# A change to a kernel

A Trainium2 kernel in Tile for eight cores. Each change is traced through the code before it is run; then its result is given, and at the end why.

## The inputs

From the reference program:

~~~python
kernel_name = 'mk_hybrid_d1_jaxref_r8_488964'
~~~

The reference program's inputs, by name, type and shape, before any split over the cores:

~~~text
L0_attn_a_x: bfloat16 [8, 256, 128]
L0_attn_a_Wq: bfloat16 [128, 128]
L0_attn_a_Wk: bfloat16 [128, 128]
L0_attn_a_Wv: bfloat16 [128, 128]
L0_attn_a_Wo: bfloat16 [128, 128]
L0_attn_a_bo: bfloat16 [128]
L0_attn_b_Wqkv: bfloat16 [384, 128]
L0_attn_b_bqkv: bfloat16 [384]
L0_attn_b_Wo: bfloat16 [128, 128]
L0_attn_b_bo: bfloat16 [128]
L0_ffn_router_w: bfloat16 [16, 128]
L0_ffn_bias: bfloat16 [16]
L0_ffn_gate_w: bfloat16 [16, 128, 128]
L0_ffn_up_w: bfloat16 [16, 128, 128]
L0_ffn_down_w: bfloat16 [16, 128, 128]
L0_ffn_sh_gate_w: bfloat16 [128, 256]
L0_ffn_sh_up_w: bfloat16 [128, 256]
L0_ffn_sh_down_w: bfloat16 [256, 128]
~~~

## The kernel

This version passes the check below.

~~~python
import numpy as np
import concourse.bass as bass
import concourse.tile as tile
from concourse import mybir
from concourse.kernels.custom_comms.mesh import tile_mesh_allgather_device
F32 = mybir.dt.float32
BF = mybir.dt.bfloat16
HF = mybir.dt.float16
ALU = mybir.AluOpType
ACT = mybir.ActivationFunctionType
AX = mybir.AxisListType
ET = mybir.EngineType
EXPS = "natural_log_exp_and_others"
SILUS = "silu_and_others"
ATT_ORDER = (
    "pk:2 pq:3 k2v q2a k1a p1_8:4|p1_11:5 k3a rr8 p1_9:6|p1_10:7 q0a rr9 pv:4 q1a rr11 q3a p1_6:6 k0a "
    "rr10 p1_4:3|p1_7:5 vba rr4 mt20:2 ma20w p1_3:4|p1_2:7 rr7 p1_5:3|p2_11:2 rr5 ex11 p2_8:5 ex8 rr6 "
    "p2_10:2|p2_9:3 ex10 rr2 mt10:5 ex9 p1_1:6 ma10w av10 p1_0:2 rr3 p2_7:7|p2_5:5 ex7 rr1 av9 p1_12:3 "
    "p2_4:4 ex5 rr0 p1_14:7 p2_6:6 ex4 p1_13:5 rr12 mt00:2 ex6 p1_15:4 ma00w av11 av5 rr13 p2_1:3|p2_0:6 "
    "ex1 rr14 mt30:2 p2_2:5 ex0 ma30h p2_3:3 rr15 av6 ex2 av7 av0 p2_13:7 ex3 mt31:2 av4 ex13 p2_12:6 "
    "ma31h ex12 p2_15:4|p2_14:5 av2 ex15 av3 av13 av1 ex14 av15 av8 av12 av14 "
).split()
WARM1 = 256
WARM2 = 256
LAST_DOWN = 6
MOE_ORDER = (
    "pl:1 h3:2 tanh h8:3 sc s2 h7:4 silu3 prA h5:5 prB red silu7 h2:6 mx1 h1:7 mx0 sk1 silu8 u7:1 sk0 e1 "
    "u2:2 e0 wv1 silu2 u5:4 wv0 tt7 h0:3 silu1 h4:6 rec silu0 u8:1 c41 c40 tt2 silu4 pcT:7 u0:3 cT tt8 "
    "h6:6 silu5 cbm7:2,7 tt0 u3:1 cb7 u1:5 tt5 silu6 cbm1:3,2 g27p cb8 tt1 u6:6 u4:4 cb2 tt3 g28p "
    "cbm5:7,5 cb1 tt4 cbm3:2,1 cb5 d7 g22v g21p cb6 d0 tt6 d2 cb3 d8 g25v cb4 g26p g23v d1 d5 g24v d3 d4 "
    "d6 "
).split()
def input_shard_spec():
    return {"L0_attn_a_x": (("core_a", "core_b", "hbm"), None, None)}
def _consts():
    import ml_dtypes
    p = np.arange(128)
    ident = np.eye(128, dtype=np.float32)
    causal = (np.arange(64)[None, :] >= (p % 64)[:, None]).astype(np.float32)
    blk = np.zeros((128, 16, 9), np.float32)
    blk[p, p // 8, :] = 1.0
    sel = (np.arange(16)[None, :] == (p % 32)[:, None]).astype(np.float32)
    hm = (((p // 8) % 4)[:, None] == np.arange(4)[None, :]).astype(np.float32)
    er = ((p % 32)[:, None] == (8 * ((np.arange(4) + 1) % 4))[None, :]).astype(np.float32)
    bfc = np.concatenate([ident, causal, blk.reshape(128, 144), sel], axis=1).astype(ml_dtypes.bfloat16)
    fc = np.concatenate([hm, hm / np.sqrt(8.0), er], axis=1).astype(np.float32)
    return bfc, fc
def kernel(tc, ins, outs):
    nc = tc.nc
    out = outs[0]
    V, S, G, T = nc.vector, nc.scalar, nc.gpsimd, nc.tensor
    bfc_np, fc_np = _consts()
    bfc_d = nc.inline_tensor(bfc_np, name="bfc")
    fc_d = nc.inline_tensor(fc_np, name="fcst")
    with tc.sbuf_pool(name="w", bufs=1) as wp, tc.sbuf_pool(name="act", bufs=1) as ap, tc.sbuf_pool(
        name="roll", bufs=4
    ) as rp, tc.psum_pool(name="ps", bufs=1) as pp:
        every = wp.tile([128, 8, 256], BF, name="every")
        res = pp.tile([128, 512], F32, tag="res", name="res")
        def bank(i, name, dt=F32):
            return pp.tile([128, 512 if dt == F32 else 1024], dt, tag=f"b{i}", name=name)
        dma = nc.sync.dma_start
        x0 = wp.tile([128, 2, 128], BF, name="x0")
        dma(x0[:], ins["L0_attn_a_x"][0].rearrange("(p c) d -> p c d", c=2))
        wa = wp.tile([128, 4, 128], BF, name="wa")
        bfc = wp.tile([128, 352], BF, name="bfc_s")
        dma(bfc[:], bfc_d[:])
        for i, k in ((1, "Wk"), (0, "Wq"), (2, "Wv"), (3, "Wo")):
            dma(wa[:, i, :], ins["L0_attn_a_" + k][:, :])
        ident = bfc[:, 0:128]
        causal = bfc[:, 128:192]
        blk = bfc[:, 192:336]
        sel = bfc[:, 336:352]
        fcst = wp.tile([128, 12], F32, name="fcst_s")
        dma(fcst[:], fc_d[:])
        hm = fcst[:, 0:4]
        hms = fcst[:, 4:8]
        er = fcst[:, 8:12]
        bo = wp.tile([1, 2, 128], BF, name="bo_s")
        dma(bo[:, 0, :], ins["L0_attn_a_bo"][:].unsqueeze(0))
        rw = wp.tile([16, 128], BF, name="rw")
        dma(rw[:], ins["L0_ffn_router_w"][:, :])
        rb = wp.tile([128, 16], BF, name="rb")
        dma(rb[:], ins["L0_ffn_bias"][:].unsqueeze(0).to_broadcast([128, 16]))
        gw = wp.tile([128, 18, 128], BF, name="gw")
        uw = wp.tile([128, 18, 128], BF, name="uw")
        dw = wp.tile([128, 18, 128], BF, name="dw")
        for t, k in ((gw, "sh_gate_w"), (uw, "sh_up_w")):
            dma(t[:, 0:2, :].rearrange("p e f -> p (e f)"), ins["L0_ffn_" + k][:, :])
        dma(dw[:, 0:2, :], ins["L0_ffn_sh_down_w"].rearrange("(e d) f -> d e f", e=2))
        wb = wp.tile([128, 4, 128], BF, name="wb")
        bqb = wp.tile([128, 4], BF, name="bqb")
        def experts(hf):
            for t, k in ((gw, "gate_w"), (uw, "up_w"), (dw, "down_w")):
                dma(t[:, 2 + 8 * hf : 10 + 8 * hf, :], ins["L0_ffn_" + k][8 * hf : 8 * hf + 8].rearrange("e d f -> d e f"))
        experts(0)
        wqkv = ins["L0_attn_b_Wqkv"].rearrange("(h c d) i -> c h d i", h=16, c=3, d=8)
        bqkv = ins["L0_attn_b_bqkv"].rearrange("(h c d) -> c h d", h=16, c=3, d=8)
        for c in range(3):
            dma(wb[:, c, :], wqkv[c])
            dma(bqb[:, c : c + 1], bqkv[c].unsqueeze(2))
        dma(wb[:, 3, :], ins["L0_attn_b_Wo"][:, :])
        experts(1)
        dma(bo[:, 1, :], ins["L0_attn_b_bo"][:].unsqueeze(0))
        with tc.manual_schedule(engines={ET.PE, ET.Activation, ET.DVE, ET.Pool}):
            S.preload_act_table_set(EXPS)
            zer = wp.tile([128, 256], HF, name="zer")
            G.memset(zer[:], 0.0)
            eps = wp.tile([128, 1], F32, name="eps")
            G.memset(eps[:], 1e-5)
            one1 = wp.tile([1, 128], BF, name="one1")
            G.memset(one1[:], 1.0)
            va = wp.tile([128, 2, 16, 9], HF, name="va")
            G.memset(va[:], 1.0)
            identh = wp.tile([128, 128], HF, name="identh")
            vb = wp.tile([128, 2, 16, 9], HF, name="vb")
            Mj = [wp.tile([128, 2, 128], HF, name=f"M{j}") for j in range(4)]
            rt = {}
            junk = {}
            def warm_bank(i):
                junk[0] = bank(i, "junk")
            def warm(n, w=256):
                for _ in range(n):
                    T.matmul(junk[0][:, 0:w], zer[:, 0:128], zer[:, 0:w], start=True, stop=True, skip_group_check=True)
            def late_memsets():
                G.memset(vb[:], 1.0)
                for j in range(4):
                    G.memset(Mj[j][:], 0.0)
                for tag in "bd":
                    rt[tag] = dict(
                        gs=ap.tile([128, 2, 8], F32, name="gs" + tag),
                        c4=ap.tile([128, 2, 4, 32], HF, name="c4" + tag),
                        sm=ap.tile([128, 2, 17], F32, name="smk" + tag),
                        sc=ap.tile([128, 2, 17], F32, name="sc" + tag),
                    )
                    G.memset(rt[tag]["gs"][:], -1e30)
                    G.memset(rt[tag]["c4"][:], 0.0)
                    G.memset(rt[tag]["sm"][:], 1e30)
                    G.memset(rt[tag]["sc"][:], 2e-20)
            def layernorm(x, tag, banks, jb, natural=False, mid=None, post=None, fill=(0, 0, 0)):
                st = ap.tile([128, 2, 6], F32, name="st" + tag)
                mv = ap.tile([128, 2, 2], F32, name="mv" + tag)
                rs = ap.tile([128, 2], F32, name="rs" + tag)
                xc = ap.tile([128, 2, 128], HF, name="xc" + tag)
                xn = ap.tile([128, 2, 128], HF, name="xn" + tag)
                xT = ap.tile([128, 256], HF, name="xT" + tag)
                warm_bank(jb)
                for c in range(2):
                    V.bn_stats(st[:, c, :], x[c])
                for c in range(2):
                    V.bn_aggr(mv[:, c, :], st[:, c, :])
                S.activation(rs[:], mv[:, :, 1], ACT.Ln, bias=eps[:])
                S.activation(rs[:], rs[:], ACT.Exp, scale=-0.5)
                if post is not None:
                    post()
                for c in range(2):
                    V.tensor_scalar(xc[:, c, :], x[c], mv[:, c, 0:1], None, op0=ALU.subtract)
                if mid is not None:
                    mid()
                warm(fill[0])
                pt = [bank(banks[c], f"xt{c}", HF) for c in range(2)]
                for c in range(2):
                    V.tensor_scalar(xn[:, c, :], xc[:, c, :], rs[:, c : c + 1], None, op0=ALU.mult)
                    T.transpose(pt[c][:, 0:128], xn[:, c, :], identh[:])
                    warm(fill[1 + c])
                for c in range(2):
                    dst = xT[:].rearrange("p (t c) -> p c t", c=2)[:, c, :] if natural else xT[:, c * 128 : c * 128 + 128]
                    V.tensor_copy(dst, pt[c][:, 0:128])
                return xT
            resc = [res[:, 0:128], res[:, 128:256]]
            waT = wp.tile([128, 512], BF, name="waT")
            warm_bank(7)
            warm(8)
            pw = bank(1, "pw", BF)
            def wa_t(i):
                T.transpose(pw[:, i * 128 : i * 128 + 128], wa[:, i, :], ident)
            def a_mid():
                G.tensor_copy(identh[:], ident)
                wa_t(1)
                wa_t(0)
                S.copy(waT[:, 0:256], pw[:, 0:256])
            xT = layernorm([x0[:, 0, :], x0[:, 1, :]], "a", (2, 3), 7, natural=True, mid=a_mid, fill=(2, 0, 1))
            wa_t(2)
            T.matmul(res[:, 0:256], ident, x0[:].rearrange("p c d -> p (c d)"), start=True, stop=False, skip_group_check=True)
            S.copy(waT[:, 256:384], pw[:, 256:384])
            pk, pq, pvv = bank(4, "pk"), bank(5, "pq"), bank(6, "pv")
            T.matmul(pk[:, 0:256], waT[:, 128:256], xT[:], start=True, stop=True)
            T.matmul(pq[:, 0:256], waT[:, 0:128], xT[:], start=True, stop=True)
            for c in range(2):
                T.matmul(pvv[:, c * 128 : c * 128 + 128], xT[:, c * 128 : c * 128 + 128], waT[:, 256:384], start=True, stop=True)
            wa_t(3)
            T.matmul(
                res[:, 0:256].rearrange("p (c d) -> p c d", c=2),
                one1[:],
                bo[:, 0:1, :].to_broadcast([1, 2, 128]),
                start=False,
                stop=False,
                skip_group_check=True,
            )
            warm(4)
            rk = ap.tile([128, 256], HF, name="rk")
            ek = ap.tile([128, 256], HF, name="ek")
            mq = ap.tile([128, 256], HF, name="mq")
            eq = ap.tile([128, 256], HF, name="eq")
            kT = ap.tile([128, 256], HF, name="kTa")
            qT = ap.tile([128, 256], HF, name="qTa")
            ktok = ap.tile([128, 2, 128], HF, name="ktok")
            km = ap.tile([128, 4, 256], HF, name="km")
            S.activation(rk[:], pk[:, 0:256], ACT.Relu, scale=-1.0)
            V.tensor_scalar(mq[:], pq[:, 0:256], 0.0, None, op0=ALU.min)
            S.activation(ek[:], rk[:], ACT.Exp, scale=-1.0)
            S.activation(eq[:], mq[:], ACT.Exp)
            V.scalar_tensor_tensor(kT[:], pk[:, 0:256], 0.0, ek[:], op0=ALU.max, op1=ALU.add)
            V.scalar_tensor_tensor(qT[:], pq[:, 0:256], 0.0, eq[:], op0=ALU.max, op1=ALU.add)
            S.copy(waT[:, 384:512], pw[:, 384:512])
            S.activation(km[:, 3, :], kT[:], ACT.Identity, scale=hm[:, 3:4])
            for j in range(3):
                V.tensor_scalar(km[:, j, :], kT[:], hm[:, j : j + 1], None, op0=ALU.mult)
            pkt = bank(2, "pkt", HF)
            for c in range(2):
                T.transpose(pkt[:, c * 128 : c * 128 + 128], kT[:, c * 128 : c * 128 + 128], identh[:])
            warm(2)
            S.copy(ktok[:].rearrange("p c d -> p (c d)"), pkt[:, 0:256])
            S.copy(va[:, :, :, 0:8], pvv[:, 0:256].rearrange("p (c h d) -> p c h d", c=2, d=8))
            sbt = (3, 4, 5, 1)
            sbanks = [bank(sbt[b], f"sb{b}") for b in range(4)]
            sm = [ap.tile([128, 8, 64], HF, name=f"sm{b}") for b in range(4)]
            def scores(c):
                for j in (0, 1, 3, 2):
                    for par in range(2):
                        t0 = c * 128 + par * 64
                        for b in (3, 0, 2, 1):
                            T.matmul(
                                sbanks[b][64 * par : 64 * par + 64, (c * 4 + j) * 64 : (c * 4 + j) * 64 + 64],
                                km[32 * b : 32 * b + 32, j, t0 : t0 + 64],
                                qT[32 * b : 32 * b + 32, t0 : t0 + 64],
                                start=True,
                                stop=True,
                            )
            scores(0)
            pst = bank(6, "pst")
            va2 = va[:].rearrange("p c h e -> p c (h e)")
            T.matmul(pst[:, 0:144], ktok[0:64, 0, :], va2[0:64, 0, :], start=True, stop=True)
            T.matmul(pst[:, 144:288], ktok[:, 0, :], va2[:, 0, :], start=True, stop=True)
            T.matmul(pst[:, 288:432], ktok[:, 0, :], va2[:, 0, :], start=True, stop=False)
            T.matmul(pst[:, 288:432], ktok[0:64, 1, :], va2[0:64, 1, :], start=False, stop=True)
            scores(1)
            stt = ap.tile([128, 3, 144], HF, name="stt")
            smr = ap.tile([128, 4, 8, 64], HF, name="smr")
            cm4 = causal.unsqueeze(1).to_broadcast([128, 4, 64])
            def sbv(b, c):
                return sbanks[b][:, c * 256 : c * 256 + 256].rearrange("p (j e) -> p j e", j=4)
            def sbcopy(b, c):
                S.copy(smr[:, b, 4 * c : 4 * c + 4, :], sbv(b, c))
            def mask(eng, b, c, raw):
                src = smr[:, b, 4 * c : 4 * c + 4, :] if raw else sbv(b, c)
                eng.tensor_tensor(sm[b][:, 4 * c : 4 * c + 4, :], src, cm4, op=ALU.mult)
            def rows_of(par):
                return slice(64 * par, 64 * par + 64)
            def inter(c, par):
                T.matmul(
                    pav[c][par][rows_of(par), 0:144],
                    qT[:, c * 128 + par * 64 : c * 128 + par * 64 + 64],
                    stt[:, c * 2 + par - 1, :],
                    start=False,
                    stop=True,
                    skip_group_check=True,
                )
            def av_heads(b, c, first):
                for j in range(4):
                    h = 4 * b + j
                    for par in range(2):
                        T.matmul(
                            pav[c][par][rows_of(par), h * 9 : h * 9 + 9],
                            sm[b][rows_of(par), c * 4 + j, :],
                            va[rows_of(par), c, h, :],
                            start=(first and j == 0),
                            stop=True,
                            skip_group_check=True,
                        )
            for c in range(2):
                sbcopy(3, c)
                sbcopy(2, c)
                sbcopy(1, c)
                mask(V, 0, c, False)
                mask(G, 3, c, True)
                mask(V, 2, c, True)
                mask(V, 1, c, True)
                if c == 0:
                    V.tensor_tensor(
                        stt[:],
                        pst[:, 0:432].rearrange("p (c e) -> p c e", c=3),
                        blk.unsqueeze(1).to_broadcast([128, 3, 144]),
                        op=ALU.mult,
                    )
            den = ap.tile([128, 2, 16], F32, name="den")
            oa = ap.tile([128, 2, 16, 8], HF, name="oa")
            oT = ap.tile([128, 256], HF, name="oTa")
            pav = []
            pvs = []
            ot = []
            for c in range(2):
                pav.append([bank((2, 3)[c], f"pav{c}0"), bank((7, 5)[c], f"pav{c}1")])
                pv = [pav[c][par][:, 0:144].rearrange("p (h e) -> p h e", h=16) for par in range(2)]
                for b in (0, 2, 1, 3):
                    av_heads(b, c, b == 0)
                if c == 0:
                    inter(0, 1)
                    warm_bank(6)
                else:
                    inter(1, 0)
                    inter(1, 1)
                warm(1)
                pvs.append(pv)
            wbT = wp.tile([128, 512], BF, name="wbT")
            rwT = wp.tile([128, 16], BF, name="rwT")
            pwb = bank(1, "wtb", BF)
            for i in range(4):
                T.transpose(pwb[:, i * 128 : i * 128 + 128], wb[:, i, :], ident)
            T.transpose(pwb[:, 512:528], rw[:], ident[0:16, 0:16])
            for c in range(2):
                for par in range(2):
                    r = rows_of(par)
                    V.tensor_scalar(den[r, c, :], pvs[c][par][r, :, 8], 1e-5, None, op0=ALU.add)
            for c in range(2):
                V.reciprocal(den[:, c, :], den[:, c, :])
            for c in range(2):
                for par in range(2):
                    r = rows_of(par)
                    V.tensor_tensor(
                        oa[r, c], pvs[c][par][r, :, 0:8], den[r, c, :].unsqueeze(2).to_broadcast([64, 16, 8]), op=ALU.mult
                    )
            S.copy(wbT[:], pwb[:, 0:512])
            S.copy(rwT[:], pwb[:, 512:528])
            late_memsets()
            rb2 = wp.tile([128, 2, 16], F32, name="rb2")
            for c in range(2):
                G.tensor_scalar(rb2[:, c, :], rb[:], 2.0, 3.0, op0=ALU.mult, op1=ALU.add)
            for c in range(2):
                ot.append(bank((1, 2)[c], f"ot{c}", HF))
                T.transpose(ot[c][:, 0:128], oa[:, c].rearrange("p h d -> p (h d)"), identh[:])
                V.tensor_copy(oT[:, c * 128 : c * 128 + 128], ot[c][:, 0:128])
                warm(2)
            oTc = oT[:].rearrange("p (t c) -> p c t", c=2)
            for c in range(2):
                T.matmul(resc[c], oTc[:, c, :], waT[:, 384:512], start=False, stop=True, skip_group_check=True)
            bq32 = wp.tile([128, 4], F32, name="bq32")
            bqh = wp.tile([128, 8], F32, name="bqh")
            G.tensor_copy(bq32[:, 0:3], bqb[:, 0:3])
            for j in range(4):
                G.tensor_tensor(bqh[:, j : j + 1], bq32[:, 0:1], hms[:, j : j + 1], op=ALU.mult)
                G.tensor_tensor(bqh[:, 4 + j : 5 + j], bq32[:, 1:2], hm[:, j : j + 1], op=ALU.mult)
                G.tensor_tensor(bqh[:, 4 + j : 5 + j], bqh[:, 4 + j : 5 + j], er[:, j : j + 1], op=ALU.add)
            def moe(tag, mid, fill):
                R = rt[tag]
                xT = layernorm(resc, "m" + tag, (6, 7), 5, mid=mid, post=lambda: S.preload_act_table_set(SILUS), fill=fill)
                ph, pu, aa, gg, gc = {}, {}, {}, {}, {}
                def h_mm(i, bk):
                    ph[i] = bank(bk[0], "ph")
                    for k in range(2):
                        T.matmul(ph[i][:, k * 256 : k * 256 + 256], gw[:, 2 * i + k, :], xT[:], start=True, stop=True)
                def u_mm(i, bk):
                    pu[i] = bank(bk[0], "pu")
                    for k in range(2):
                        T.matmul(pu[i][:, k * 256 : k * 256 + 256], uw[:, 2 * i + k, :], xT[:], start=True, stop=True)
                def silu(i):
                    aa[i] = rp.tile([128, 512], HF, name="a_silu", bufs=9)
                    S.activation(aa[i][:], ph[i][:], ACT.Silu)
                def tt(i):
                    gg[i] = rp.tile([128, 512], HF, name="g_act", bufs=9)
                    V.tensor_tensor(gg[i][:], aa[i][:], pu[i][:], op=ALU.mult)
                pcb, cb = {}, {}
                def cb_mm(i0, bk):
                    for i in (i0, i0 + 1):
                        pcb[i] = bank(bk[i - i0], "pcb")
                    for k in range(2):
                        for i in (i0, i0 + 1):
                            b = (i - 1) % 4
                            e = 2 * i + k - 2
                            T.matmul(
                                pcb[i][:, k * 256 : k * 256 + 256],
                                sel[32 * b : 32 * b + 32, e : e + 1].to_broadcast([32, 128]),
                                cT[32 * b : 32 * b + 32, :],
                                start=True,
                                stop=True,
                            )
                def cb_copy(i):
                    cb[i] = rp.tile([128, 512], HF, name="cb", bufs=8)
                    S.copy(cb[i][:], pcb[i][:])
                def g2(i, eng):
                    gc[i] = rp.tile([128, 512], HF, name="g2", bufs=8)
                    eng.tensor_tensor(gc[i][:], gg[i][:], cb[i][:], op=ALU.mult)
                def down(i):
                    g = gg[i] if i == 0 else gc[i]
                    for k in range(2):
                        for c in range(2):
                            T.matmul(
                                resc[c],
                                g[:, k * 256 + c * 128 : k * 256 + c * 128 + 128],
                                dw[:, 2 * i + k, :],
                                start=False,
                                stop=(i == LAST_DOWN and k == 1),
                                skip_group_check=True,
                            )
                gs, c4, smk, sc = R["gs"], R["c4"], R["sm"], R["sc"]
                th = ap.tile([128, 2, 16], F32, name="th" + tag)
                s2 = ap.tile([128, 8, 2, 4], F32, name="s2" + tag)
                prs = ap.tile([128, 8, 6], F32, name="prs" + tag)
                m8 = ap.tile([128, 2, 8], F32, name="m8" + tag)
                e8 = ap.tile([128, 2, 8], F32, name="e8" + tag)
                wv = ap.tile([128, 2, 17], F32, name="wv" + tag)
                ws = ap.tile([128, 2], F32, name="ws" + tag)
                cT = ap.tile([128, 256], HF, name="cT" + tag)
                def routing(step):
                    if step == "s2":
                        V.tensor_tensor(
                            s2[:],
                            th[:].rearrange("p c (g a) -> p (c g) a", a=4).unsqueeze(2).to_broadcast([128, 8, 2, 4]),
                            rb2[:].rearrange("p c (g a) -> p (c g) a", a=4).unsqueeze(2).to_broadcast([128, 8, 2, 4]),
                            op=ALU.add,
                        )
                    elif step in ("prA", "prB"):
                        s2f = s2[:].rearrange("p g r a -> p g (r a)")
                        lo, w, sh = (0, 4, 1) if step == "prA" else (4, 2, 2)
                        V.tensor_tensor(prs[:, :, lo : lo + w], s2f[:, :, 0:w], s2f[:, :, sh : sh + w], op=ALU.add)
                    elif step == "red":
                        V.tensor_reduce(gs[:, :, 0:4], prs[:].rearrange("p (c g) s -> p c g s", c=2), axis=AX.X, op=ALU.max)
                    elif step == "rec":
                        V.reciprocal(ws[:], ws[:])
                    else:
                        c = int(step[-1])
                        step = step[:-1]
                        if step == "mx":
                            V.max(m8[:, c, :], gs[:, c, :])
                        elif step == "sk":
                            V.scalar_tensor_tensor(
                                smk[:, c, 0:16].rearrange("p (g a) -> p g a", a=4),
                                gs[:, c, 0:4].unsqueeze(2).to_broadcast([128, 4, 4]),
                                m8[:, c, 1:2],
                                s2[:, 4 * c : 4 * c + 4, 0, :],
                                op0=ALU.is_ge,
                                op1=ALU.mult,
                            )
                        elif step == "e":
                            V.max(e8[:, c, :], smk[:, c, 0:16])
                        elif step == "wv":
                            V.scalar_tensor_tensor(
                                wv[:, c, :],
                                smk[:, c, :],
                                e8[:, c, 3:4],
                                sc[:, c, :],
                                op0=ALU.is_ge,
                                op1=ALU.mult,
                                accum_out=ws[:, c : c + 1],
                            )
                        else:
                            V.tensor_scalar(
                                c4[:, c, :, 0:16],
                                wv[:, c, 0:16].unsqueeze(1).to_broadcast([128, 4, 16]),
                                ws[:, c : c + 1],
                                2.5,
                                op0=ALU.mult,
                                op1=ALU.mult,
                            )
                for item in MOE_ORDER:
                    name, _, bk = item.partition(":")
                    bk = [int(x) for x in bk.split(",")] if bk else []
                    if name == "pl":
                        pl = bank(bk[0], "pl")
                        for c in range(2):
                            T.matmul(pl[:, c * 16 : c * 16 + 16], xT[:, c * 128 : c * 128 + 128], rwT[:], start=True, stop=True)
                    elif name == "tanh":
                        S.activation(th[:], pl[:, 0:32].rearrange("p (c e) -> p c e", c=2), ACT.Tanh, scale=0.5)
                    elif name == "sc":
                        S.activation(sc[:, :, 0:16], th[:], ACT.Identity, bias=1.0)
                    elif name == "pcT":
                        pc = bank(bk[0], "pc", HF)
                        for c in range(2):
                            T.transpose(pc[:, c * 128 : c * 128 + 128], c4[:, c, :, :].rearrange("p b e -> p (b e)"), identh[:])
                    elif name == "cT":
                        S.copy(cT[:], pc[:, 0:256])
                    elif name.startswith("cbm"):
                        cb_mm(int(name[3:]), bk)
                    elif name.startswith("cb"):
                        cb_copy(int(name[2:]))
                    elif name.startswith("silu"):
                        silu(int(name[4:]))
                    elif name.startswith("tt"):
                        tt(int(name[2:]))
                    elif name.startswith("g2"):
                        g2(int(name[2]), G if name[3] == "p" else V)
                    elif name[0] == "h":
                        h_mm(int(name[1:]), bk)
                    elif name[0] == "u":
                        u_mm(int(name[1:]), bk)
                    elif name[0] == "d":
                        down(int(name[1:]))
                    else:
                        routing(name)
                if tag == "b":
                    S.preload_act_table_set(EXPS)
            moe("b", None, (6, 1, 1))
            xT = layernorm(resc, "c", (6, 7), 5, fill=(6, 1, 1))
            T.matmul(
                res[:, 0:256].rearrange("p (c d) -> p c d", c=2),
                one1[:],
                bo[:, 1:2, :].to_broadcast([1, 2, 128]),
                start=False,
                stop=False,
                skip_group_check=True,
            )
            kj = ap.tile([128, 4, 256], HF, name="kj")
            qj = ap.tile([128, 4, 256], HF, name="qj")
            q2 = ap.tile([128, 4, 256], HF, name="q2")
            pav = bank(1, "pavb")
            pb, pr, pms, cpt = {}, {}, {}, {}
            def evac(kind, j, act):
                src, dst, bcol, mk, hcol = (pb["pq"], qj, 0, hms, j) if kind == "q" else (pb["pk"], kj, 1, hm, 4 + j)
                if act:
                    S.activation(dst[:, j, :], src[:, 0:256], ACT.Identity, bias=bqh[:, hcol : hcol + 1], scale=mk[:, j : j + 1])
                else:
                    V.tensor_scalar(
                        dst[:, j, :], src[:, 0:256], mk[:, j : j + 1], bqh[:, hcol : hcol + 1], op0=ALU.mult, op1=ALU.add
                    )
            def score(kind, n, half):
                j, b = n // 4, n % 4
                rows = slice(32 * b, 32 * b + 32)
                t = pb[kind + str(n)]
                cols = slice(half * 256, half * 256 + 256)
                blk_ = slice(half * 128, half * 128 + 128)
                if kind == "p1_":
                    T.matmul(t[:, cols], qj[rows, j, blk_], kj[rows, j, :], start=True, stop=True)
                else:
                    T.matmul(t[:, cols], kj[rows, j, blk_], q2[rows, j, :], start=True, stop=True)
            def neg_max(n, raw):
                j, b = n // 4, n % 4
                col = 32 * b + 8 * ((j + 1) % 4)
                src = raw if raw is not None else pb["p1_" + str(n)][:].rearrange("p (c k) -> p c k", c=2)
                V.tensor_reduce(Mj[j][:, :, col], src, axis=AX.X, op=ALU.max, negate=True)
            def av_b(n):
                j, b = n // 4, n % 4
                h = 4 * b + j
                for c in range(2):
                    for kt in range(2):
                        T.matmul(
                            pav[:, c * 144 + h * 9 : c * 144 + h * 9 + 9],
                            pr[n][:, kt, c * 128 : c * 128 + 128],
                            vb[:, kt, h, :],
                            start=(kt == 0),
                            stop=(kt == 1),
                            skip_group_check=True,
                        )
            def keep_warm(w):
                T.matmul(res[:, 256 : 256 + w], zer[:, 0:128], zer[:, 0:w], start=False, stop=True, skip_group_check=True)
            def split(tok):
                m = 3 if tok[:3] in ("p1_", "p2_") else 2
                return tok[:m], tok[m:]
            for item in ATT_ORDER:
                toks = [x.partition(":") for x in item.split("|")]
                for tok, _, bk in toks:
                    if bk:
                        pb[tok] = bank(int(bk), tok, HF if tok[:2] == "mt" else F32)
                name = toks[0][0]
                head, arg = split(name)
                if name == "pq" or name == "pk":
                    lo = 0 if name == "pq" else 128
                    T.matmul(pb[name][:, 0:256], wbT[:, lo : lo + 128], xT[:], start=True, stop=True)
                elif name == "pv":
                    for c in range(2):
                        T.matmul(
                            pb["pv"][:, c * 128 : c * 128 + 128], xT[:, c * 128 : c * 128 + 128], wbT[:, 256:384], start=True, stop=True
                        )
                elif name[:2] == "vb":
                    vsrc = pb["pv"][:, 0:256].rearrange("p (c h d) -> p c h d", c=2, d=8)
                    (S.copy if name[2] == "a" else V.tensor_copy)(vb[:, :, :, 0:8], vsrc)
                elif name[0] in "kq" and name[1].isdigit():
                    evac(name[0], int(name[1]), name[2] == "a")
                elif head in ("p1_", "p2_"):
                    for half in range(2):
                        for tok, _, _ in toks:
                            hd, n = split(tok)
                            score(hd, int(n), half)
                    if head == "p1_":
                        keep_warm(WARM1)
                elif head == "cp":
                    n = int(arg)
                    cpt[n] = [rp.tile([128, 2, w], HF, name=f"cp{w}", bufs=3) for w in (256, 128, 64)]
                    S.copy(cpt[n][0][:], pb["p1_" + arg][:].rearrange("p (c k) -> p c k", c=2))
                elif head in ("po", "pp"):
                    a, o = cpt[int(arg)][0 if head == "po" else 1 :][:2]
                    w = 128 if head == "po" else 64
                    G.tensor_tensor(o[:], a[:, :, 0:w], a[:, :, w : 2 * w], op=ALU.max)
                elif head == "rr":
                    neg_max(int(arg), cpt[int(arg)][2][:] if int(arg) in cpt else None)
                elif head == "mt":
                    j = int(arg[0])
                    for c in range(2):
                        T.transpose(pb[name][:, c * 128 : c * 128 + 128], Mj[j][:, c, :], identh[:])
                elif head == "ma":
                    j = int(arg[0])
                    r = slice(0, 128) if arg[2] == "w" else slice(64 * int(arg[1]), 64 * int(arg[1]) + 64)
                    V.tensor_tensor(q2[r, j, :], qj[r, j, :], pb["mt" + arg[:2]][r, 0:256], op=ALU.add)
                elif head == "ex":
                    n = int(arg)
                    pr[n] = rp.tile([128, 2, 256], HF, name="pr", bufs=10)
                    S.activation(pr[n][:], pb["p2_" + arg][:].rearrange("p (k q) -> p k q", k=2), ACT.Exp)
                elif head == "av":
                    av_b(int(arg))
                    keep_warm(WARM2)
            rden = ap.tile([128, 2, 4, 4], F32, name="rden")
            ob = ap.tile([128, 2, 4, 4, 8], HF, name="ob")
            pv = pav[:, 0:288].rearrange("p (c b j e) -> p c b j e", c=2, b=4, j=4)
            for c in range(2):
                V.reciprocal(rden[:, c], pv[:, c, :, :, 8])
            for c in range(2):
                V.tensor_tensor(
                    ob[:, c],
                    pv[:, c, :, :, 0:8],
                    rden[:, c].unsqueeze(3).to_broadcast([128, 4, 4, 8]),
                    op=ALU.mult,
                )
            oT = ap.tile([128, 256], HF, name="oTb")
            ot = [bank(6 + c, f"otb{c}", HF) for c in range(2)]
            for c in range(2):
                T.transpose(ot[c][:, 0:128], ob[:, c].rearrange("p b j d -> p (b j d)"), identh[:])
                V.tensor_scalar(oT[:, c * 128 : c * 128 + 128], ot[c][:, 0:128], bq32[:, 2:3], None, op0=ALU.add)
                T.matmul(resc[c], oT[:, c * 128 : c * 128 + 128], wbT[:, 384:512], start=False, stop=True, skip_group_check=True)
            moe("d", None, (6, 1, 1))
            mine = ap.tile([128, 2, 128], BF, name="mine")
            V.tensor_copy(mine[:, 0, :], resc[0])
            S.copy(mine[:, 1, :], resc[1])
        tile_mesh_allgather_device(
            tc, every[:], mine[:].rearrange("p c d -> p (c d)"), "R p f -> S p R f", replica_groups=[list(range(8))]
        )
        nc.sync.dma_start(out.rearrange("r (p c) d -> p r (c d)", c=2), every[:])
~~~

## The check

Each version is built for the chip and then run in the instruction-level simulator with its race detector on. The run must end, and the outputs must be finite and agree with the reference within bounds. A version can fail by a data race, a semaphore race, a deadlock, NaN or inf, wrong values, a read of memory that it has not written, or a refusal by the build. The simulator fills memory that was never written with NaN and refuses most reads of bytes that still belong to an earlier tile. Tile gives a tile its slot at its first write; tiles of one tag take their slots in the order in which the code first writes them, while other ready work may be reordered; a deadlock over slots is found when the kernel is built.

## Change 1, to the kernel above

~~~diff
--- before.py
+++ after.py
@@ -13,15 +13,15 @@
 EXPS = "natural_log_exp_and_others"
 SILUS = "silu_and_others"
 ATT_ORDER = (
-    "pk:2 pq:3 k2v q2a k1a p1_8:4|p1_11:5 k3a rr8 p1_9:6|p1_10:7 q0a rr9 pv:4 q1a rr11 q3a p1_6:6 k0a "
-    "rr10 p1_4:3|p1_7:5 vba rr4 mt20:2 ma20w p1_3:4|p1_2:7 rr7 p1_5:3|p2_11:2 rr5 ex11 p2_8:5 ex8 rr6 "
-    "p2_10:2|p2_9:3 ex10 rr2 mt10:5 ex9 p1_1:6 ma10w av10 p1_0:2 rr3 p2_7:7|p2_5:5 ex7 rr1 av9 p1_12:3 "
-    "p2_4:4 ex5 rr0 p1_14:7 p2_6:6 ex4 p1_13:5 rr12 mt00:2 ex6 p1_15:4 ma00w av11 av5 rr13 p2_1:3|p2_0:6 "
-    "ex1 rr14 mt30:2 p2_2:5 ex0 ma30h p2_3:3 rr15 av6 ex2 av7 av0 p2_13:7 ex3 mt31:2 av4 ex13 p2_12:6 "
-    "ma31h ex12 p2_15:4|p2_14:5 av2 ex15 av3 av13 av1 ex14 av15 av8 av12 av14 "
+    "pq:2 pk:3 q0v k0a k2v k3a k1a p1_2:4|p1_3:5 pv:6 rr2 q1a q3a rr3 p1_1:7|p1_0:3 vba p1_13:4 rr1 q2a "
+    "rr0 p1_4:5|p1_6:6 rr6 mt00:2 ma00w rr4 p1_7:7|p1_5:3 rr7 p2_1:6|p1_12:2 p2_3:5 ex1 rr5 p2_2:7 ex3 "
+    "rr12 p1_10:6 ex2 mt10:3 rr13 ma10w p2_0:5|p1_9:2 rr10 mt30:7 ex0 ma30h p2_5:4|p1_11:3 rr9 ex5 "
+    "p2_7:5|p1_8:6 p2_13:7 rr11 ex7 ex13 rr8 p2_4:2|p1_14:4 ex4 p2_12:5|p1_15:3 rr14 mt20:7 ex12 p2_6:6 "
+    "ma20w rr15 ex6 p2_8:2|p2_10:4 mt31:5 ex8 ma31h ex10 p2_9:7|p2_11:3 ex9 p2_14:6|p2_15:2 av6 av7 ex11 "
+    "av2 av0 av10 av1 ex14 av4 av5 av9 av12 av3 ex15 av13 av11 av8 av14 av15 "
 ).split()
-WARM1 = 256
-WARM2 = 256
+WARM1 = 0
+WARM2 = 0
 LAST_DOWN = 6
 MOE_ORDER = (
     "pl:1 h3:2 tanh h8:3 sc s2 h7:4 silu3 prA h5:5 prB red silu7 h2:6 mx1 h1:7 mx0 sk1 silu8 u7:1 sk0 e1 "
@@ -238,13 +238,13 @@
                                 stop=True,
                             )
             scores(0)
+            scores(1)
             pst = bank(6, "pst")
             va2 = va[:].rearrange("p c h e -> p c (h e)")
             T.matmul(pst[:, 0:144], ktok[0:64, 0, :], va2[0:64, 0, :], start=True, stop=True)
             T.matmul(pst[:, 144:288], ktok[:, 0, :], va2[:, 0, :], start=True, stop=True)
             T.matmul(pst[:, 288:432], ktok[:, 0, :], va2[:, 0, :], start=True, stop=False)
             T.matmul(pst[:, 288:432], ktok[0:64, 1, :], va2[0:64, 1, :], start=False, stop=True)
-            scores(1)
             stt = ap.tile([128, 3, 144], HF, name="stt")
             smr = ap.tile([128, 4, 8, 64], HF, name="smr")
             cm4 = causal.unsqueeze(1).to_broadcast([128, 4, 64])
@@ -330,8 +330,6 @@
                     V.tensor_tensor(
                         oa[r, c], pvs[c][par][r, :, 0:8], den[r, c, :].unsqueeze(2).to_broadcast([64, 16, 8]), op=ALU.mult
                     )
-            S.copy(wbT[:], pwb[:, 0:512])
-            S.copy(rwT[:], pwb[:, 512:528])
             late_memsets()
             rb2 = wp.tile([128, 2, 16], F32, name="rb2")
             for c in range(2):
@@ -341,6 +339,8 @@
                 T.transpose(ot[c][:, 0:128], oa[:, c].rearrange("p h d -> p (h d)"), identh[:])
                 V.tensor_copy(oT[:, c * 128 : c * 128 + 128], ot[c][:, 0:128])
                 warm(2)
+            S.copy(wbT[:], pwb[:, 0:512])
+            S.copy(rwT[:], pwb[:, 512:528])
             oTc = oT[:].rearrange("p (t c) -> p c t", c=2)
             for c in range(2):
                 T.matmul(resc[c], oTc[:, c, :], waT[:, 384:512], start=False, stop=True, skip_group_check=True)
@@ -551,7 +551,8 @@
                             skip_group_check=True,
                         )
             def keep_warm(w):
-                T.matmul(res[:, 256 : 256 + w], zer[:, 0:128], zer[:, 0:w], start=False, stop=True, skip_group_check=True)
+                if w:
+                    T.matmul(res[:, 256 : 256 + w], zer[:, 0:128], zer[:, 0:w], start=False, stop=True, skip_group_check=True)
             def split(tok):
                 m = 3 if tok[:3] in ("p1_", "p2_") else 2
                 return tok[:m], tok[m:]
~~~

### Trace

**Step 1. Hunks in order.**
- `ATT_ORDER` is replaced. It sets the issue order and the bank (tags b2 to b7) of `pq`, `pk`, `pv`, every `p1_`, `p2_` and `mt`, and places the `ex` and `av` items, so it also governs the `pr` tiles.
- `WARM1` and `WARM2` become 0.
- `scores(1)` moves above the four `pst` matmuls (sbanks b3, b4, b5, b1; `pst` b6).
- The copies out of `pwb` (b1) into `wbT` and `rwT` move below the `ot` loop, whose first tile is also in b1.
- `keep_warm` gains `if w:`, touching res columns 256 on.

**Step 2. First attention items, bank owners.** Does each bank lose its readers before its next tile?
- `pq:2` is read by q0v, q1a, q3a, q2a; the next b2 tile is `mt00:2`, after q2a.
- `pk:3` is read by k0a, k2v, k3a, k1a; the next b3 tile is `p1_0:3`, after all four.
- b4: p1_2, rr2, then `p1_13:4`.
- b5: p1_3, rr3, then `p1_4:5`.
- b6: pv, `vba`, then `p1_6:6`.
- b7: p1_1, rr1, then `p1_7:7`.

Each reader stands ahead of the next owner. Operands also stand ready: p1_2 and p1_3 (j=0) follow q0v and k0a, p1_13 (j=3) follows q3a and k3a, and p1_4 (j=1) follows q1a and k1a.

**Step 3. Middle and late bank owners, and the maxima.**
- b2: mt00 (ma00w), p1_12 (rr12), p1_9 (rr9), p2_4 (ex4), p2_8 (ex8), p2_15.
- b3: p1_0 (rr0), p1_5 (rr5), mt10 (ma10w), p1_11 (rr11), p1_15 (rr15), p2_11.
- b4: p1_13 (rr13), p2_5 (ex5), p1_14 (rr14), p2_10.
- b5: p1_4 (rr4), p2_3 (ex3), p2_0 (ex0), p2_7 (ex7), p2_12 (ex12), mt31.
- b6: p1_6 (rr6), p2_1 (ex1), p1_10 (rr10), p1_8 (rr8), p2_6 (ex6), p2_14.
- b7: p1_7 (rr7), p2_2 (ex2), mt30 (ma30h), p2_13 (ex13), mt20 (ma20w), p2_9.

In text order every reader precedes the next writer. Maxima: mt00 follows rr2, rr3, rr1, rr0; mt10 follows rr6, rr4, rr7, rr5; mt20 follows rr10, rr9, rr11, rr8. mt30 follows only rr12 and rr13, but `ma30h` takes rows 0 to 63, which are b=0 and 1, and p2_13 and p2_12 read only those. mt31 follows rr14 and rr15 and serves rows 64 to 127 for p2_14 and p2_15. Mixed groups such as `p2_1:6|p1_12:2` are scored by each token's own `split(tok)`. The values come out as intended, provided that each reader itself can run.

**Step 4. Can every `ex` run? The `pr` slots.** The line is `pr[n] = rp.tile([128, 2, 256], HF, name="pr", bufs=10)`, and the only reader is `av_b(n)`, on TensorE. The `ex` order in the new string is 1, 3, 2, 0, 5, 7, 13, 4, 12, 6, 8, 10, 9, 11, 14, 15. The first `av` in the string is `av6`, after `p2_14:6|p2_15:2`, which itself follows `ex9`.

Before `ex8`, ten tiles were written: n = 1, 3, 2, 0, 5, 7, 13, 4, 12, 6. None has been read by an `av`. `ex8` is the eleventh write, so ACT must hold it until some `av` of the first ten has run and released its tile.

The old string had av10, av9, av11, av5 and av6 ahead of its eleventh `ex` (ex2), so at most ten were live there. The count of 10 was not raised in the diff.

**Step 5. Can an `av` run before `ex8`?** TensorE's issue order after p2_6 is: p2_8|p2_10, mt31, p2_9|p2_11, then p2_14|p2_15, then av6, av7, and so on. The block is under `tc.manual_schedule(engines={ET.PE, ET.Activation, ...})`, so these engines keep the written order.
- p2_9 needs b7, freed by ma20w; p2_11 needs b3, freed by rr15. Both can go.
- p2_14 needs b6, freed by ex6, the tenth `ex`. That can go.
- p2_15 needs b2, owned by p2_8, whose reader is `ex8`. The loop `for half` issues p2_14 half 0, then p2_15 half 0, which is the first write of the new b2 tile, so TensorE stops there.

The cycle: `ex8` on ACT waits for a `pr` slot; the slot waits for an `av`; every `av` stands behind p2_15 on TensorE; p2_15 waits for b2, held by p2_8 until `ex8` has read it. No other engine frees anything: DVE's remaining ma31h touches b5 and q2 only. Whether slots rotate or come from a free list does not matter, since no `av` at all comes earlier.

**Step 6. `scores(1)` ahead of `pst`.** The sbcopies of both halves came after `scores(1)` in the text before and still do. `pst` needs b6 from `pvv`, read by the `va` copy on ACT, which is ahead of every sbcopy. Nothing waits backwards, so this one is only an order change on TensorE.

**Step 7. Moved copies out of `pwb`.** `ot[0]` takes b1, and its first transpose now stands in the text before `S.copy(wbT[:], pwb[:, 0:512])`. Is that a second cycle? The copies sit on ACT; before them ACT has only the sbcopies and earlier work, none depending on `ot`. They read only TensorE transposes issued earlier. So TensorE waits at ot0 until ACT has done both copies, and then proceeds. The first readers of `rwT` (`pl`) and `wbT` (`pq`) come later. It costs a wait, not a hang, given that scheduling happens after all accessors have been traced.

**Step 8. Warm constants.** With w = 0, `if w:` skips the matmul, so no empty slice is issued. Columns 256 on of `res` are then never written, but `resc` covers only 0 to 255. Harmless.

**Step 9. Weighing.** The cycle of step 5 is fixed by the order string and by `bufs=10`, and does not depend on timing. Slot deadlocks are found when the kernel is built, ahead of any value. Steps 2, 3 and 6 to 8 give no competing fault. The forecast is a deadlock between `ex8` and `p2_15` over the `pr` slots and bank 2.

Verdict before the run: it deadlocks (chance of passing: 4 in 100).

### Result

The version deadlocked.

~~~text
concourse.bass_interp.DeadlockException: Deadlock detected!
Tile pr_927 (needed by I-928, InstActivation from kernel.py::607) is waiting for a slot of tag 'pr' (without tag= or offset=, a tile's tag is its name) of pool 'roll' (bufs=10); all of that tag's slots are held by pr_835, pr_841, pr_847, pr_864, pr_874, pr_886, pr_888, pr_897, pr_909, pr_916.
Tile p2_15_941 (needed by I-943, InstMatmult from kernel.py::534) is waiting for a slot of tag 'b2' of pool 'ps' (bufs=1); all of that tag's slots are held by p2_8_918.
If the tiles on a line above must be live at the same time, raise bufs= for their tag or give some of them another tag.
Core 0, ins I-931, InstActivation from kernel.py::607 deadlocked waiting for instruction I-928, InstActivation from kernel.py::607 to start in instruction I-931
Core 0, ins I-939, InstActivation from kernel.py::607 deadlocked waiting for instruction I-931, InstActivation from kernel.py::607 to start in instruction I-939
Core 0, ins I-944, InstMatmult from kernel.py::534 deadlocked waiting for instruction I-943, InstMatmult from kernel.py::534 to start in instruction I-944
Core 0, ins I-945, InstMatmult from kernel.py::534 deadlocked waiting for instruction I-943, InstMatmult from kernel.py::534 to start in instruction I-945
Core 0, ins I-946, InstMatmult from kernel.py::545 deadlocked waiting for instruction I-945, InstMatmult from kernel.py::534 to start in instruction I-946
Core 0, ins I-947, InstMatmult from kernel.py::545 deadlocked waiting for instruction I-946, InstMatmult from kernel.py::545 to start in instruction I-947
Core 0, ins I-948, InstMatmult from kernel.py::545 deadlocked waiting for instruction I-947, InstMatmult from kernel.py::545 to start in instruction I-948
Core 0, ins I-949, InstMatmult from kernel.py::545 deadlocked waiting for instruction I-947, InstMatmult from concourse/kernel
~~~

## Trying a fix

Steps 4 and 5 found it. `pr_927`, needed by I-928, is `ex8`'s tile; the ten holders from `pr_835` to `pr_916` are the earlier `ex` tiles. `p2_15_941`, needed by I-943, waits on `b2`, held by `p2_8_918`. Sixteen slots break the cycle and keep the new order.

~~~diff
--- before.py
+++ after.py
@@ -604,5 +604,5 @@
                 elif head == "ex":
                     n = int(arg)
-                    pr[n] = rp.tile([128, 2, 256], HF, name="pr", bufs=10)
+                    pr[n] = rp.tile([128, 2, 256], HF, name="pr", bufs=16)
                     S.activation(pr[n][:], pb["p2_" + arg][:].rearrange("p (k q) -> p k q", k=2), ACT.Exp)
                 elif head == "av":
~~~

The string has sixteen `ex` items, so with sixteen slots none waits for an `av`: `ex8` reads `p2_8`, bank 2 falls free, `p2_15` and then `av6` run. Thirteen `ex` items precede `av6`, so 11 slots would lean on the choice of freed slot. Six more tiles of 1024 bytes add 6 KiB per partition, which should fit in about 208 KiB. The remaining bank chain has no backward wait; a wrong value hidden so far is the main risk. Chance of passing: 90 in 100.

The patched version passed the check.

The run confirms that sixteen `pr` slots remove the deadlock and that no second fault stood behind it for the check; the patched version was not run on a chip. The patch cures the fault and keeps the whole change, giving up 6 KiB of SBUF per partition. Another place to mend is `ATT_ORDER`, with some `av` items moved ahead of `ex8`. Whether 11 slots would do was not run.

## Why change 1 failed

The deciding rule, which the message itself gives, is that a tile waits for a free slot of its tag; under `tc.manual_schedule` for PE and Activation, neither engine passes its waiting instruction. Before the change, the old string placed av10, av9, av11, av5 and av6 ahead of its eleventh `ex` (ex2), so `pr` slots came free while `ex` items were still being issued, and ten were enough.

On a chip. The build stops while the instructions are being ordered, so no program exists and nothing reaches a chip.

The trace in hindsight. The forecast was right. Step 4 decided it by counting the unread `pr` tiles, and step 5 closed the cycle. Step 4's count for the old string also holds.

One remark in step 5 is too narrow: `ma31h` does not touch "b5 and q2 only", since it also reads `qj`. That frees no slot that the stalled engines wait for, so the conclusion stands. Step 3's bank lists hold on a recount.

The pass of the patched version bears out steps 6, 7 and 8 for the simulator, though no run tested those hunks alone.

To carry over. When an order string is rewritten, count at each write of a rolling tag how many earlier tiles still await their last reader. Where that count reaches `bufs`, check whether the readers that would free a slot stand behind an instruction that needs the stalled writer.
